# A change to a kernel

A Trainium2 kernel in raw Bass. Each change is traced through the code before it is run; then its result is given, and at the end why.

## The inputs

From the reference program:

~~~python
kernel_name = 'mk_seq_postln_d2_jaxref_r8_1ee4e5'
~~~

The reference program's inputs, by name, type and shape:

~~~text
L0_attn_x: float32 [4, 1024, 128]
L0_attn_W0: float32 [256, 128]
L0_attn_b0: float32 [256]
L0_attn_W1: float32 [256, 128]
L0_attn_b1: float32 [256]
L0_ffn_wg: float32 [8, 128]
L0_ffn_w1: float32 [8, 256, 128]
L0_ffn_w3: float32 [8, 256, 128]
L0_ffn_w2: float32 [8, 128, 256]
L1_attn_Wq: float32 [128, 512]
L1_attn_Wk: float32 [128, 64]
L1_attn_Wv: float32 [128, 64]
L1_attn_Wo: float32 [256, 128]
L1_ffn_gate_w: float32 [8, 128]
L1_ffn_gate_b: float32 [8]
L1_ffn_w1: float32 [8, 128, 256]
L1_ffn_b1: float32 [8, 256]
L1_ffn_w2: float32 [8, 256, 128]
L1_ffn_b2: float32 [8, 128]
~~~

## The kernel

This version passes the check below. Parts that the changes do not touch are left out, as marked.

~~~python
from contextlib import ExitStack
import numpy as np
import concourse.bass as bass
from concourse import mybir
F32 = mybir.dt.float32
F32R = mybir.dt.float32r
ALU = mybir.AluOpType
ACT = mybir.ActivationFunctionType
AX = mybir.AxisListType
P = 128
BATCH = 4
SEQ = 1024
CH = 512
NC = SEQ // CH
NT = SEQ // P
TPC = CH // P
E = 8
HALF = 2
UNITS = NC * E * HALF
LAG = 4
NU, NB, NX = 4, 6, 8
NP = 3
QT = 2
NQ = NT // QT
PAIRS = 5
HEADS, KV, HD = 8, 2, 32
G = HEADS // KV
ROT = HD // 4
RH = ROT // 2
NH = HEADS + KV
QKV = HEADS * HD + 2 * KV * HD
MU = G * TPC * NC
EPS = 1e-5
SCALE = float(HD) ** -0.5
def max_unit(m):
    gc, u = divmod(m, MU)
    g, qc = divmod(gc, NC)
    c, jt = divmod(u, G * TPC)
    return g, jt // TPC, qc * TPC + jt % TPC, c
def summed(k):
    return k // NT * (NT - 1) + k % NT
def unit(n):
    c, eh = divmod(n, E * HALF)
    return c, eh, slice(c * CH, (c + 1) * CH)
def woven(main, side, start, every):
    out, side = [], list(side)
    for n, step in enumerate(main):
        out.append(step)
        if n >= start and (n - start) % every == 0 and side:
            out.append(side.pop(0))
    return out + side
def recurrence_steps():
    out = []
    for k in range(2 * NC):
        out += [("gate", k), ("hidden", k), ("state", k)]
    return out + [("next_x",)] + norm_steps(0) + route_steps(0)
def norm_steps(i):
    out = []
    for c in range(NC):
        out += [("norm_turn", i, c), ("norm_apply", i, c)] + [("norm_back", i, c)] * (i < 3)
    return out
def route_steps(i):
    return [("logits", i), ("choose", i)] + [("weights", i, c) for c in range(NC)]
def first_expert_steps():
    return [("mix0", n) for n in range(UNITS + LAG)]
def second_expert_steps():
    return [("mix1", n) for n in range(UNITS + LAG)]
def project_steps():
    return norm_steps(1) + [("qkv", t) for t in range(NT)] + [("ogate", k) for k in range(KV * NC)]
def head_steps():
    turns = [[("turn_heads", q, n) for n in range(PAIRS)] for q in range(NQ)]
    maxima = [("max", m) for m in range(MU)]
    out = [("stack", 0), ("stack", 1)] + turns[0] + [("stack", 2)] + turns[1] + [("stack", 3)]
    return out + woven(turns[2] + turns[3], maxima[:MU // 2], 0, 1) + maxima[MU // 2:] + [("row", 0)]
def attention_steps():
    out, m = [], MU
    for k in range(KV * NC * NT):
        gc, t = divmod(k, NT)
        for q in range(4):
            if q % 2 == 0:
                out.append(("scores", k, q // 2))
            elif k >= 1 and q == 1:
                out.append(("values", k - 1))
            elif k >= 1:
                out.append(("sum", k - 1))
            for _ in range((2, 1, 2, 1)[q]):
                if gc < KV * NC - 1 and m < MU * (gc + 2):
                    out.append(("max", m))
                    m += 1
        if gc < KV * NC - 1 and t == NT - 2:
            out.append(("row", gc + 1))
        if gc >= 1 and t < 4:
            out.append((("take_out", "denominators", "invert", "gated")[t], gc - 1))
    last = KV * NC - 1
    return out + [("values", KV * NC * NT - 1), ("sum", KV * NC * NT - 1), ("take_out", last)]
def join_steps():
    last = KV * NC - 1
    return [("denominators", last), ("invert", last), ("gated", last)] + [("project_out", c) for c in range(NC)] \
        + norm_steps(2) + route_steps(1)
def last_norm_steps():
    return norm_steps(3) + [("store", c) for c in range(NC)]
def build_network(nc, d, out):
    ctx = ExitStack()
    place = [nc.sbuf_base]
    def sb(name, shape, dt=F32, at=None):
        size = int(np.prod(shape[1:])) * 4
        if at is None:
            place[0] = (place[0] + 31) // 32 * 32
            at, place[0] = place[0], place[0] + size
        t = nc.alloc_sbuf_tensor_at(name, shape, dt, offset=at)
        where[name] = at
        ends.append(at + size)
        return t
    with ctx:
        where, ends = {}, []
        def sem(name):
            return ctx.enter_context(nc.semaphore(name))
        ps = ctx.enter_context(nc.psum_tensor("ps", [P, 8, CH], F32))
# ... lines 119 to 130 left out
        ogate_w = sb("ogate_w", [P, HEADS * HD])
        out_w = sb("out_w", [P, KV, P])
        cos = sb("cos", [P, NT, RH])
        sin = sb("sin", [P, NT, RH])
# ... lines 135 to 155 left out
        wT = [sb(f"wT{i}", [2 * E, SEQ], F32R) for i in range(2)]
        mpart = sb("mpart", [P, KV, G, NT, NC])
        mneg = sb("mneg", [P, KV * NC, G * TPC])
        mrow = sb("mrow", [G * TPC, KV * NC, P], F32R)
        h_last = sb("h_last", [P, 1])
        gT = sb("gT", [P, KV, SEQ])
        rden = sb("rden", [P, TPC, G])
        dsum = sb("dsum", [P, CH])
        val = sb("val", [P, NT, KV * HD])
        qk = sb("qk", [P, NT, NH * HD])
        g_a = sb("g_a", [P, CH], at=where["qk"])
        g_z = sb("g_z", [P, CH], at=where["qk"] + 4 * CH)
        g_s = sb("g_s", [P, CH], at=where["qk"] + 8 * CH)
        hid = sb("hid", [P, SEQ], at=where["qk"] + 12 * CH)
        kT = sb("kT", [3 * HD + 1, KV, SEQ], F32R)
        region = where["kT"]
        qT = sb("qT", [3 * HD + 1, KV * NC, G, CH], F32R)
        stack = sb("stack", [P, 2, QT, NH, 3 * HD], F32R)
        rope = [sb(f"rope{i}", [P, QT, NH, RH]) for i in range(4)]
        prob = [sb(f"prob{n}", [P, G, CH], at=at)
                for n, at in enumerate((where["stack"], where["stack"] + 4 * G * CH, where["xh2"]))]
        psum = [sb(f"psum{n}", [P, 2, CH], at=where[at]) for n, at in enumerate(("xT2", "wT1"))]
        raw = sb("raw", [P, 5, E * 2 * P], at=region)
        e_t = sb("e_t", [P, CH], at=region)
        e_u = sb("e_u", [P, NU, CH], at=region + 4 * CH)
        e_h = sb("e_h", [P, NB, CH], at=region + 4 * CH * (1 + NU))
        e_hh = sb("e_hh", [P, NX, CH], F32R, at=region + 4 * CH * (1 + NU + NB))
        e_hl = sb("e_hl", [P, NX, CH], F32R, at=region + 4 * CH * (1 + NU + NB + NX))
        assert max(ends) <= nc.sbuf_usable_end, (max(ends), nc.sbuf_usable_end)
        RNN, MAXB, OB, SB0 = 4, 0, 2, 5
        DB = (3,) * (KV * NC - 1) + (6,)
        NORM_TURN = {0: 4, 1: 7, 2: 7, 3: 7}
        NORM_BACK = {0: 4, 1: 3, 2: 7}
        ROUTE = {0: 4, 1: 7}
        SPREAD, DOWN, OUTB = 4, 6, 7
        PROJ = (3, 7)
        HEADB = 2
        const_made, vec_const = sem("const_made"), sem("vec_const")
        small_in, raw_in = sem("small_in"), [sem(f"raw_in{n}") for n in range(5)]
        names = [f"norm{i}_{x}" for i in range(4) for x in ("in", "turned", "var", "rstd", "done", "back")]
        names += [f"{x}{i}_made" for i in range(3) for x in ("xh", "xT", "xl")]
        names += [f"route{i}_{x}" for i in range(2) for x in ("mm", "logit", "exp", "weight", "turned", "wT")]
        names += [f"mix{i}_{x}" for i in range(2) for x in ("mm", "act", "h", "hi", "lo", "down")]
        names += """gate_mm gate_made hidden_mm hidden_made gru_state gru_sum vec_step
            hi_made lo_made
            qkv_mm qkv_read rope_done stack_act stack_vec heads_turned headT_made
            ogate_mm ogate_done max_mm max_red max_neg mrow_turned mrow_made mrow_placed
            score_mm prob_made pv_mm pv_read pair_summed third_summed fourth_summed den_mm den_read den_turned rden_made
            rden_mm att_made wo_mm out_stored next_in ones_row""".split()
        s = {n: sem(n) for n in names}
        turn_sems = range(s[names[0]].num, s[names[-1]].num + 1)
        assert len(turn_sems) == len(names)
        raws = [("up0", up_w[0]), ("gate_up", gate_up_w), ("down0", down_w[0]),
                ("up1", up_w[1]), ("down1", down_w[1])]
        PAIR_ORDER = (PAIRS - 1,) + tuple(range(PAIRS - 1))
        def headT(pair, q):
            if pair < G * KV // 2:
                g, j = divmod(2 * pair, G)
                c, half = divmod(q, 2)
                return qT[0:3 * HD, g * NC + c, j:j + 2, half * QT * P:(half + 1) * QT * P]
            return kT[0:3 * HD, :, q * QT * P:(q + 1) * QT * P]
        def turn(steps, b=None, nxt=None):
            held = set(x for st in steps for x in (st[0], st[:2]))
            attention, experts0, experts1 = "scores" in held, "mix0" in held, "mix1" in held
            def ordinal(gc):
                return gc - 1 if gc else (KV * NC - 1 if attention else 0)
            def max_ordinal(m):
                return ordinal(m // MU) * MU + m % MU
            with nc.Block() as block:
                @block.tensor
                def _(pe):
                    def mm3(to, w, k, xhi, xlo, start=True, stop=True):
                        cols = slice(k * P, (k + 1) * P)
                        pe.matmul(to, w[:, 0, cols], xhi, start=start, stop=False)
                        pe.matmul(to, w[:, 1, cols], xhi, start=False, stop=False)
                        return pe.matmul(to, w[:, 0, cols], xlo, start=False, stop=stop)
                    def gate(k):
                        layer, c = divmod(k, NC)
                        if k == 0 and not attention:
                            pe.wait_ge(small_in, SMALL)
                            pe.wait_ge(const_made, 4)
                            pe.wait_ge(vec_const, 3)
                        if k >= 1:
                            pe.wait_ge(s["gru_state"], k)
                        x = (x_seq if layer == 0 else hid)[:, c * CH:(c + 1) * CH]
                        pe.matmul(ps[:, RNN], gru_w[:, layer, 0:P], x, start=True, stop=True)\
                          .then_inc(s["gate_mm"], 1)
                    def hidden(k):
                        layer, c = divmod(k, NC)
                        pe.wait_ge(s["gate_made"], k + 1)
                        x = (x_seq if layer == 0 else hid)[:, c * CH:(c + 1) * CH]
                        pe.matmul(ps[:, RNN], gru_w[:, layer, P:2 * P], x, start=True, stop=True)\
                          .then_inc(s["hidden_mm"], 1)
                    def norm_turn(i, c):
                        pe.wait_ge(s[f"norm{i}_in"], NC if i in (0, 2) else c + 1)
                        if c >= 1:
                            pe.wait_ge(s[f"norm{i}_done"], c)
                            if i in (0, 2):
                                pe.wait_ge(s[f"xT{i}_made"], c)
                        elif i == 1 and experts1:
                            pe.wait_ge(s["route1_wT"], NC)
                        elif i == 3 and "ogate" in held:
                            pe.wait_ge(s["ogate_done"], KV * NC)
                        for t in range(TPC):
                            tok = (c * TPC + t) * P
# ... lines 261 to 263 left out
                    def norm_back(i, c):
                        pe.wait_ge(s[f"norm{i}_done"], c + 1)
                        if c >= 1:
                            pe.wait_ge(s[f"xT{i}_made"], c)
                        for t in range(TPC):
                            mm = pe.transpose(ps[:, NORM_BACK[i], t * P:(t + 1) * P],
                                              x_tok[:, c * TPC + t], ident[:])
                        mm.then_inc(s[f"norm{i}_back"], 1)
                    def logits(i):
                        x = xT[2 * i]
                        pe.wait_ge(s[f"xT{2 * i}_made"], NC)
                        for t in range(NT):
                            mm = pe.matmul(ps[:, ROUTE[i], t * E:(t + 1) * E], x[:, t * P:(t + 1) * P],
                                           route_w[:, i], start=True, stop=True)
                        mm.then_inc(s[f"route{i}_mm"], 1)
                    def weights(i, c):
                        pe.wait_ge(s[f"route{i}_weight"], 1)
                        if c >= 1:
                            pe.wait_ge(s[f"route{i}_wT"], c)
                        for t in range(TPC):
                            mm = pe.transpose(ps[0:2 * E, ROUTE[i], t * P:(t + 1) * P],
                                              wstack[:, c * TPC + t].bitcast(F32), ident[:])
                        mm.then_inc(s[f"route{i}_turned"], 1)
                    def spread(i, n):
                        c, eh, tok = unit(n)
                        m = n // HALF
                        if m >= 2:
                            pe.wait_ge(s[f"mix{i}_h"], 2 * (m - 1))
                        pe.matmul(ps[:, SPREAD + m % 2], pick[:, eh // HALF:eh // HALF + 1].broadcast_to([2 * E, P]),
                                  wT[i][:, tok], start=True, stop=True)
                    def down(i, n):
                        c, eh, tok = unit(n)
                        if eh == 0 and c >= 1:
                            pe.wait_ge(s[f"norm{1 + 2 * i}_in"], c)
                        if n == 0 and i == 0 and attention:
                            pe.wait_ge(s["att_made"], KV * NC)
                        if eh == 0 and i == 1:
                            if c == 0 and experts0:
                                pe.wait_ge(s["norm1_in"], NC)
                            pe.matmul(ps[:, DOWN], down_b[:], wT[1][:, tok].bitcast(F32), start=True, stop=False)
                        pe.wait_ge(s[f"mix{i}_hi"], n + 1)
                        pe.wait_ge(s[f"mix{i}_lo"], n + 1)
                        mm3(ps[:, DOWN], down_w[i], eh, e_hh[:, n % NX], e_hl[:, n % NX],
                            start=i == 0 and eh == 0, stop=eh == E * HALF - 1).then_inc(s[f"mix{i}_down"], 1)
                    def mix0(n):
                        if n == 0:
                            pe.wait_ge(s["route0_wT"], NC)
                            pe.wait_ge(s["xl0_made"], NC)
                            if not attention:
                                pe.wait_ge(s["lo_made"], len(raws))
                        if n == 1 and attention:
                            pe.wait_ge(s["pv_read"], KV * NC)
                        if n < UNITS:
                            c, eh, tok = unit(n)
                            if n % HALF == 0:
                                spread(0, n)
                            if n >= 2:
# ... lines 321 to 341 left out
                    def qkv(t):
                        if t == 0:
                            pe.wait_ge(s["xT1_made"], NC)
                        if t >= 2:
                            pe.wait_ge(s["qkv_read"], t - 1)
                        pe.matmul(ps[:, PROJ[t % 2], 0:QKV], xT[1][:, t * P:(t + 1) * P], qkv_w[:],
                                  start=True, stop=True).then_inc(s["qkv_mm"], 1)
                    def ogate(k):
                        g, c = divmod(k, NC)
                        if k < 2:
                            pe.wait_ge(s["qkv_read"], NT - 1 + k)
                        else:
                            pe.wait_ge(s["ogate_done"], k - 1)
                        pe.matmul(ps[:, PROJ[k % 2]], ogate_w[:, g * P:(g + 1) * P],
                                  xT[1][:, c * CH:(c + 1) * CH], start=True, stop=True).then_inc(s["ogate_mm"], 1)
                    def turn_heads(q, turned):
                        n, pair = q * PAIRS + turned, PAIR_ORDER[turned]
                        if turned == 0:
                            pe.wait_ge(s["stack_act"], 2 * (q + 1))
                            pe.wait_ge(s["stack_vec"], q + 1)
                        if n == 0:
                            pe.wait_ge(s["ogate_done"], KV * NC)
                        if n >= 4:
                            pe.wait_ge(s["headT_made"], n - 3)
                        for j in range(2):
                            for t in range(QT):
                                mm = pe.transpose(ps[0:3 * HD, HEADB + n % 4, (j * QT + t) * P:(j * QT + t + 1) * P],
                                                  stack[:, q % 2, t, 2 * pair + j].bitcast(F32), ident[:])
                        mm.then_inc(s["heads_turned"], 1)
                    def max_(m):
                        g, j, t, c = max_unit(m)
                        n = max_ordinal(m)
                        if m == 0:
                            pe.wait_ge(s["headT_made"], NQ // NC * PAIRS)
                        if m == MU // NC:
                            pe.wait_ge(s["headT_made"], (NQ - 1) * PAIRS + 1)
                        if n >= 2:
                            pe.wait_ge(s["max_red"], n - 1)
                        if m % MU == 0 and ordinal(m // MU) >= 1:
                            pe.wait_ge(s["mrow_made"], ordinal(m // MU))
                        pe.matmul(ps[:, MAXB + m % 2], qT[0:3 * HD, g * NC + t // TPC, j, t % TPC * P:(t % TPC + 1) * P],
                                  kT[0:3 * HD, g, c * CH:(c + 1) * CH], start=True, stop=True)\
                          .then_inc(s["max_mm"], 1)
                    def row(gc):
                        pe.wait_ge(s["max_neg"], ordinal(gc) + 1)
                        pe.transpose(ps[0:G * TPC, MAXB, 0:P], mneg[:, gc], ident[:]).then_inc(s["mrow_turned"], 1)
                    def scores(k, p):
                        gc, t = divmod(k, NT)
                        if t == 0 and p == 0 and gc >= 1:
                            pe.wait_ge(s["mrow_placed"], 16 * (ordinal(gc) + 1))
                        for j in (2 * p, 2 * p + 1):
                            n = k * G + j
                            if n >= 3:
                                pe.wait_ge(s["prob_made"], n - 2)
                            pe.matmul(ps[:, SB0 + n % 3], kT[:, gc // NC, t * P:(t + 1) * P], qT[:, gc, j],
                                      start=True, stop=True).then_inc(s["score_mm"], 1)
                    def values(k):
                        gc, t = divmod(k, NT)
                        g = gc // NC
                        pe.wait_ge(s["prob_made"], G * (k + 1))
                        if t == 0 and gc >= 1:
                            pe.wait_ge(s["pv_read"], gc)
                        for j in range(G):
                            mm = pe.matmul(ps[j * HD:(j + 1) * HD, OB], val[:, t, g * HD:(g + 1) * HD],
                                           prob[k % NP][:, j], start=t == 0, stop=t == NT - 1)
                        mm.then_inc(s["pv_mm"], 1)
                    def denominators(gc):
                        for x in ("pair", "third", "fourth"):
                            pe.wait_ge(s[f"{x}_summed"], (NT - 1) * (gc + 1))
                        if gc >= 1:
                            pe.wait_ge(s["att_made"], gc)
                        for j in range(G):
                            mm = pe.matmul(ps[j * HD:(j + 1) * HD, DB[gc]], ones[:], psum[j // 2][:, j % 2],
                                           start=True, stop=True)
                        mm.then_inc(s["den_mm"], 1)
                    def invert(gc):
                        pe.wait_ge(s["den_read"], gc + 1)
                        for t in range(TPC):
                            mm = pe.transpose(ps[:, DB[gc], t * P:(t + 1) * P], dsum[:, t * P:(t + 1) * P], ident[:])
                        mm.then_inc(s["den_turned"], 1)
                    def gated(gc):
                        pe.wait_ge(s["rden_made"], gc + 1)
                        for t in range(TPC):
                            for j in range(G):
                                mm = pe.matmul(ps[j * HD:(j + 1) * HD, DB[gc], t * P:(t + 1) * P],
                                               rden[:, t, j:j + 1].broadcast_to([P, HD]), ident[:], start=True, stop=True)
                        mm.then_inc(s["rden_mm"], 1)
                    def project_out(c):
                        pe.wait_ge(s["att_made"], KV * NC)
                        if c >= 1:
                            pe.wait_ge(s["norm2_in"], c)
                        for g in range(KV):
                            mm = pe.matmul(ps[:, OUTB], out_w[:, g], gT[:, g, c * CH:(c + 1) * CH],
                                           start=g == 0, stop=g == KV - 1)
                        mm.then_inc(s["wo_mm"], 1)
                    own = dict(gate=gate, hidden=hidden, norm_turn=norm_turn, norm_back=norm_back, logits=logits,
                               weights=weights, mix0=mix0, mix1=mix1, qkv=qkv, ogate=ogate, turn_heads=turn_heads,
                               max=max_, row=row, scores=scores, values=values, denominators=denominators,
                               invert=invert, gated=gated, project_out=project_out)
                    for name, *which in steps:
                        if name in own:
                            own[name](*which)
                @block.scalar
                def _(act):
                    def split(n):
                        act.wait_ge(raw_in[n], 16)
                        act.activation(raws[n][1][:, 0], raw[:, n], ACT.Copy).then_inc(s["hi_made"], 1)
                    def gate(k):
                        layer = k // NC
                        act.wait_ge(s["gate_mm"], k + 1)
                        act.activation(g_z[:], ps[:, RNN], ACT.Tanh, scale=0.5, bias=gru_hb[:, layer, 0:1])\
                           .then_inc(s["gate_made"], 1)
                    def hidden(k):
                        layer = k // NC
                        act.wait_ge(s["hidden_mm"], k + 1)
                        act.activation(g_s[:], ps[:, RNN], ACT.Tanh, scale=0.5, bias=gru_hb[:, layer, 1:2])\
                           .then_inc(s["hidden_made"], 1)
                    def norm_back(i, c):
                        tok = slice(c * CH, (c + 1) * CH)
                        act.wait_ge(s[f"norm{i}_back"], c + 1)
                        if i != 1:
                            act.activation(xh[i][:, tok], ps[:, NORM_BACK[i]], ACT.Copy).then_inc(s[f"xh{i}_made"], 1)
                        act.activation(xT[i][:, tok], ps[:, NORM_BACK[i]], ACT.Copy).then_inc(s[f"xT{i}_made"], 1)
                    def choose(i):
                        act.wait_ge(s[f"route{i}_logit"], 1)
                        act.activation(r8[1][:], r8[0][:], ACT.Exp).then_inc(s[f"route{i}_exp"], 1)
                    def weights(i, c):
                        act.wait_ge(s[f"route{i}_turned"], c + 1)
                        act.activation(wT[i][:, c * CH:(c + 1) * CH], ps[0:2 * E, ROUTE[i]], ACT.Copy)\
                           .then_inc(s[f"route{i}_wT"], 1)
                    def hi(i, n):
                        act.wait_ge(s[f"mix{i}_h"], n + 1)
                        if n >= NX:
                            act.wait_ge(s[f"mix{i}_down"], n - NX + 1)
                        act.activation(e_hh[:, n % NX], e_h[:, n % NB], ACT.Copy).then_inc(s[f"mix{i}_hi"], 1)
                    def mix0(n):
                        if n < UNITS:
                            act.wait_ge(s["mix0_mm"], n + 1)
                            if n >= NU:
                                act.wait_ge(s["mix0_h"], n - NU + 1)
                            act.activation(e_u[:, n % NU], ps[:, 2 * (n % 2)], ACT.Silu).then_inc(s["mix0_act"], 1)
                        if 1 <= n <= UNITS:
                            hi(0, n - 1)
                    def mix1(n):
                        if n == 0 and experts0:
                            act.wait_ge(s["mix0_down"], UNITS)
                        if n < UNITS:
# ... lines 489 to 496 left out
                    def qkv(t):
                        act.wait_ge(s["qkv_mm"], t + 1)
                        act.activation(qk[:, t], ps[:, PROJ[t % 2], 0:NH * HD], ACT.Copy)
                        act.activation(val[:, t], ps[:, PROJ[t % 2], NH * HD:QKV], ACT.Copy).then_inc(s["qkv_read"], 1)
                    def ogate(k):
                        g, c = divmod(k, NC)
                        act.wait_ge(s["ogate_mm"], k + 1)
                        act.activation(gT[:, g, c * CH:(c + 1) * CH], ps[:, PROJ[k % 2]], ACT.Silu)\
                           .then_inc(s["ogate_done"], 1)
                    def stack_(q):
                        if q == 0:
                            act.wait_ge(s["mix1_down" if experts1 else "mix0_down"], UNITS)
                        act.wait_ge(s["rope_done"], q + 1)
                        if q >= 2:
                            act.wait_ge(s["heads_turned"], PAIRS * (q - 1))
                        x = qk[:, q * QT:(q + 1) * QT].rearrange("p t (h f) -> p t h f", f=HD)
                        act.activation(stack[:, q % 2, :, :, 0:HD], x, ACT.Copy).then_inc(s["stack_act"], 1)
                        act.activation(stack[:, q % 2, :, 0:HEADS, 2 * HD:3 * HD], x[:, :, 0:HEADS], ACT.Copy)
                        act.activation(stack[:, q % 2, :, HEADS:NH, HD:2 * HD], x[:, :, HEADS:NH], ACT.Copy)\
                           .then_inc(s["stack_act"], 1)
                    def turn_heads(q, turned):
                        n = q * PAIRS + turned
                        act.wait_ge(s["heads_turned"], n + 1)
                        got = ps[0:3 * HD, HEADB + n % 4].rearrange("p (j t) -> p j t", j=2)
                        act.activation(headT(PAIR_ORDER[turned], q), got, ACT.Copy).then_inc(s["headT_made"], 1)
                    def scores(k, p):
                        for j in (2 * p, 2 * p + 1):
                            act.wait_ge(s["score_mm"], k * G + j + 1)
                            if k >= NP:
                                act.wait_ge(s["pv_mm"], k - NP + 1)
                                act.wait_ge(s[("pair_summed", "pair_summed", "third_summed", "fourth_summed")[j]],
                                            summed(k - NP) + ((k - NP) % NT == 0))
                            act.activation(prob[k % NP][:, j], ps[:, SB0 + (k * G + j) % 3], ACT.Exp, scale=SCALE)\
                               .then_inc(s["prob_made"], 1)
                    def denominators(gc):
                        act.wait_ge(s["den_mm"], gc + 1)
                        if gc >= 1:
                            act.wait_ge(s["den_turned"], gc)
                        act.activation(dsum[:], ps[:, DB[gc]], ACT.Copy).then_inc(s["den_read"], 1)
                    own = dict(split=split, gate=gate, hidden=hidden, norm_back=norm_back, choose=choose,
                               weights=weights, mix0=mix0, mix1=mix1, qkv=qkv, ogate=ogate, stack=stack_,
                               turn_heads=turn_heads, scores=scores, denominators=denominators)
                    for name, *which in steps:
                        if name in own:
                            own[name](*which)
                @block.vector
                def _(vec):
                    chain = [0]
                    def then(ins):
                        chain[0] += 1
                        ins.then_inc(s["vec_step"], 1)
                        vec.wait_ge(s["vec_step"], chain[0])
                    def split(n):
                        vec.wait_ge(s["hi_made"], n + 1)
                        w = raws[n][1]
                        vec.tensor_tensor(w[:, 1], raw[:, n], w[:, 0].bitcast(F32), ALU.subtract)\
                           .then_inc(s["lo_made"], 1)
                    def state(k):
# ... lines 555 to 562 left out
                        to = (hid if layer == 0 else resid)[:, c * CH:(c + 1) * CH]
                        first = 1.0 if c == 0 else hid[:, c * CH - 1:c * CH] if layer == 0 else h_last[:]
                        vec.tensor_tensor_scan(to, g_a[:], g_z[:], first, ALU.mult, ALU.add)\
                           .then_inc(s["gru_state"], 1)
# ... lines 567 to 572 left out
                    def norm_turn(i, c):
# ... lines 574 to 582 left out
                        then(last)
                        vec.tensor_scalar(var_eps[:, cs], mv[:, cs, 1], EPS, None, ALU.add)\
                           .then_inc(s[f"norm{i}_var"], 1)
                    def norm_apply(i, c):
                        vec.wait_ge(s[f"norm{i}_rstd"], c + 1)
                        tile = [ps[:, NORM_TURN[i], t * P:(t + 1) * P] for t in range(TPC)]
                        to = out_tok if i == 3 else x_tok
                        for t in range(TPC * c, TPC * (c + 1)):
                            last = vec.tensor_scalar(to[:, t], tile[t % TPC], mv[:, t, 0:1], rstd[:, t:t + 1],
                                                     ALU.subtract, ALU.mult)
                        last.then_inc(s[f"norm{i}_done"], 1)
                    def norm_back(i, c):
                        if i == 1:
                            return
                        tok = slice(c * CH, (c + 1) * CH)
                        vec.wait_ge(s[f"xT{i}_made"], c + 1)
                        vec.tensor_tensor(xl[i][:, tok], xT[i][:, tok], xh[i][:, tok].bitcast(F32), ALU.subtract)\
                           .then_inc(s[f"xl{i}_made"], 1)
                    def over(x):
                        return x.rearrange("p (t e) -> p t e", e=1).broadcast_to([P, NT, E])
                    def logits(i):
                        lg, pr, mx = r8[0][:], r8[2][:], r1[0][:]
                        vec.wait_ge(s[f"route{i}_mm"], 1)
                        got = ps[:, ROUTE[i], 0:NT * E].rearrange("p (t e) -> p t e", e=E)
                        if i == 0:
                            then(vec.tensor_copy(pr, got))
                        else:
                            bias = route_b[:].rearrange("p (t e) -> p t e", t=1).broadcast_to([P, NT, E])
                            then(vec.tensor_tensor(pr, got, bias, ALU.add))
                        then(vec.tensor_reduce(mx, pr, AX.X, ALU.max))
                        vec.tensor_tensor(lg, pr, over(mx), ALU.subtract).then_inc(s[f"route{i}_logit"], 1)
                    def choose(i):
                        ex, pr, eq, oh1, oh2 = (r[:] for r in r8[1:])
                        sm, m1, v, m2, tmp = (r[:] for r in r1[1:])
                        vec.wait_ge(s[f"route{i}_exp"], 1)
                        then(vec.tensor_reduce(sm, ex, AX.X, ALU.add))
                        then(vec.reciprocal(tmp, sm))
                        then(vec.tensor_tensor(pr, ex, over(tmp), ALU.mult))
                        ranks = rank[:].rearrange("p (t e) -> p t e", t=1).broadcast_to([P, NT, E])
                        def first_of(x, m, oh):
                            then(vec.tensor_reduce(m, x, AX.X, ALU.max))
                            then(vec.tensor_tensor(eq, x, over(m), ALU.is_equal))
                            then(vec.tensor_tensor(eq, eq, ranks, ALU.mult))
                            then(vec.tensor_reduce(v, eq, AX.X, ALU.max))
                            then(vec.tensor_tensor(oh, eq, over(v), ALU.is_equal))
                        first_of(pr, m1, oh1)
# ... lines 629 to 632 left out
                        if i == 0:
                            then(vec.tensor_tensor(sm, m1, m2, ALU.add))
                            then(vec.reciprocal(tmp, sm))
                            then(vec.tensor_tensor(pr, pr, over(tmp), ALU.mult))
                        elif ("logits", 0) in held:
                            vec.wait_ge(s["route0_turned"], NC)
                        then(vec.tensor_copy(wstack[:, :, 0:E], pr))
                        vec.tensor_tensor(wstack[:, :, E:2 * E], pr, wstack[:, :, 0:E].bitcast(F32),
                                          ALU.subtract).then_inc(s[f"route{i}_weight"], 1)
                    def add_down(i, n):
                        c, eh, tok = unit(n)
                        if eh == E * HALF - 1:
                            if i == 0 and ("norm_turn", 2) in held:
                                vec.wait_ge(s["norm2_turned"], NC)
                            if i == 1 and ("norm_turn", 1) in held:
                                vec.wait_ge(s["norm1_turned"], NC)
                            vec.wait_ge(s[f"mix{i}_down"], n + 1)
                            vec.tensor_tensor(resid[:, tok], xT[2 * i][:, tok], ps[:, DOWN], ALU.add)\
                               .then_inc(s[f"norm{1 + 2 * i}_in"], 1)
                    def mix0(n):
                        if n < UNITS:
                            vec.wait_ge(s["mix0_act"], n + 1)
                            then(vec.tensor_tensor(e_t[:], e_u[:, n % NU], ps[:, SPREAD + n // HALF % 2], ALU.mult))
                            if n >= NB:
                                vec.wait_ge(s["mix0_lo"], n - NB + 1)
                            vec.tensor_tensor(e_h[:, n % NB], e_t[:], ps[:, 2 * (n % 2) + 1], ALU.mult)\
                               .then_inc(s["mix0_h"], 1)
                            vec.wait_ge(s["mix0_h"], n + 1)
                        if n >= LAG:
                            add_down(0, n - LAG)
                    def mix1(n):
                        if n == 0 and experts0:
                            vec.wait_ge(s["mix0_lo"], UNITS)
                        if n < UNITS:
# ... lines 667 to 673 left out
                    def stack_(q):
                        cs = slice(q * QT, (q + 1) * QT)
                        vec.wait_ge(s["qkv_read"], QT * (q + 1))
                        if q == 0:
                            vec.wait_ge(s["mix1_down" if experts1 else "mix0_down"], UNITS)
                        if q >= 2:
                            vec.wait_ge(s["heads_turned"], PAIRS * (q - 1))
                        x = qk[:, cs].rearrange("p t (h f) -> p t h f", f=HD)
                        x1, x2 = x[:, :, :, 0:RH], x[:, :, :, RH:ROT]
                        co, si = (w[:, cs].rearrange("p t (h f) -> p t h f", h=1)
                                  .broadcast_to([P, QT, NH, RH]) for w in (cos, sin))
                        x1c, x2s, x2c, x1s = (r[:] for r in rope)
                        vec.tensor_tensor(x1c, x1, co, ALU.mult)
                        vec.tensor_tensor(x2s, x2, si, ALU.mult)
                        vec.tensor_tensor(x2c, x2, co, ALU.mult)
                        then(vec.tensor_tensor(x1s, x1, si, ALU.mult))
                        vec.tensor_tensor(x1, x1c, x2s, ALU.subtract)
                        vec.tensor_tensor(x2, x2c, x1s, ALU.add).then_inc(s["rope_done"], 1)
                        vec.wait_ge(s["rope_done"], q + 1)
                        vec.wait_ge(s["stack_act"], 2 * q + 1)
                        to = stack[:, q % 2]
                        qs, ks = slice(0, HEADS), slice(HEADS, NH)
                        hi = to[:, :, :, 0:HD].bitcast(F32)
                        vec.tensor_tensor(to[:, :, qs, HD:2 * HD], x[:, :, qs], hi[:, :, qs], ALU.subtract)
                        vec.tensor_tensor(to[:, :, ks, 2 * HD:3 * HD], x[:, :, ks], hi[:, :, ks], ALU.subtract)\
                           .then_inc(s["stack_vec"], 1)
                    def max_(m):
                        g, j, t, c = max_unit(m)
                        vec.wait_ge(s["max_mm"], max_ordinal(m) + 1)
                        vec.tensor_reduce(mpart[:, g, j, t, c:c + 1], ps[:, MAXB + m % 2], AX.X, ALU.max)\
                           .then_inc(s["max_red"], 1)
                    def row(gc):
                        n = ordinal(gc)
                        vec.wait_ge(s["max_red"], (n + 1) * MU)
                        vec.tensor_reduce(mneg[:, gc].rearrange("p (j t) -> p j t", j=G),
                                          mpart[:, gc // NC, :, gc % NC * TPC:(gc % NC + 1) * TPC],
                                          AX.X, ALU.max, negate=True).then_inc(s["max_neg"], 1)
                        vec.wait_ge(s["mrow_turned"], n + 1)
                        vec.tensor_copy(mrow[:, gc], ps[0:G * TPC, MAXB, 0:P]).then_inc(s["mrow_made"], 1)
                    def sum_(k):
                        gc, t = divmod(k, NT)
                        if t == 0:
                            return
                        vec.wait_ge(s["prob_made"], G * (k + 1))
                        if t == 1 and gc >= 1:
                            vec.wait_ge(s["den_mm"], gc)
                        if t >= 2:
                            vec.wait_ge(s["fourth_summed"], summed(k) - 1)
                        to = psum[1][:, 1]
                        vec.tensor_tensor(to, to if t >= 2 else prob[(k - 1) % NP][:, 3], prob[k % NP][:, 3], ALU.add)\
                           .then_inc(s["fourth_summed"], 1)
                    def take_out(gc):
                        g, c = divmod(gc, NC)
                        to = gT[:, g, c * CH:(c + 1) * CH]
                        vec.wait_ge(s["pv_mm"], NT * (gc + 1))
                        vec.tensor_tensor(to, to, ps[:, OB], ALU.mult).then_inc(s["pv_read"], 1)
                    def invert(gc):
                        vec.wait_ge(s["den_turned"], gc + 1)
                        one_of_head = ps[:, DB[gc]].rearrange("p (t j f) -> p t j f", t=TPC, j=G)[:, :, :, 0]
                        vec.reciprocal(rden[:], one_of_head).then_inc(s["rden_made"], 1)
                    def gated(gc):
                        g, c = divmod(gc, NC)
                        to = gT[:, g, c * CH:(c + 1) * CH]
                        vec.wait_ge(s["rden_mm"], gc + 1)
                        vec.wait_ge(s["pv_read"], gc + 1)
                        vec.tensor_tensor(to, to, ps[:, DB[gc]], ALU.mult).then_inc(s["att_made"], 1)
                    def project_out(c):
                        tok = slice(c * CH, (c + 1) * CH)
                        vec.wait_ge(s["wo_mm"], c + 1)
                        vec.tensor_tensor(resid[:, tok], xT[1][:, tok], ps[:, OUTB], ALU.add)\
                           .then_inc(s["norm2_in"], 1)
                    own = dict(split=split, state=state, norm_turn=norm_turn, norm_apply=norm_apply,
                               norm_back=norm_back, logits=logits, choose=choose, mix0=mix0, mix1=mix1, stack=stack_,
                               max=max_, row=row, sum=sum_, take_out=take_out, invert=invert,
                               gated=gated, project_out=project_out)
                    for name, *which in steps:
                        if name in own:
                            own[name](*which)
                @block.gpsimd
                def _(pool):
                    def norm_turn(i, c):
                        cs = slice(TPC * c, TPC * (c + 1))
                        pool.wait_ge(s[f"norm{i}_var"], c + 1)
                        pool.tensor_tensor(rstd[:, cs], var_eps[:, cs], minus_half[:], ALU.pow)\
                            .then_inc(s[f"norm{i}_rstd"], 1)
                    def sum_(k):
                        gc, t = divmod(k, NT)
                        if t == 0:
                            return
                        if t == 1 and gc >= 1:
                            pool.wait_ge(s["den_mm"], gc)
                        for name, heads, to in (("pair", slice(0, 2), psum[0][:]), ("third", slice(2, 3), psum[1][:, 0:1])):
                            pool.wait_ge(s["prob_made"], G * k + heads.stop)
                            if t >= 2:
                                pool.wait_ge(s[f"{name}_summed"], summed(k) - 1)
                            pool.tensor_tensor(to, to if t >= 2 else prob[(k - 1) % NP][:, heads],
                                               prob[k % NP][:, heads], ALU.add).then_inc(s[f"{name}_summed"], 1)
                    def lo(i, n):
                        pool.wait_ge(s[f"mix{i}_hi"], n + 1)
                        if n >= NX:
                            pool.wait_ge(s[f"mix{i}_down"], n - NX + 1)
                        pool.tensor_tensor(e_hl[:, n % NX], e_h[:, n % NB], e_hh[:, n % NX].bitcast(F32),
                                           ALU.subtract).then_inc(s[f"mix{i}_lo"], 1)
                    def mix0(n):
                        if 1 <= n <= UNITS:
                            lo(0, n - 1)
                    def mix1(n):
                        if n == 1 and experts0:
                            pool.wait_ge(s["mix0_down"], UNITS)
                        if 1 <= n <= UNITS:
                            lo(1, n - 1)
                    def stack_(q):
                        if q == 0:
                            pool.wait_ge(s["mix1_down" if experts1 else "mix0_down"], UNITS)
                            pool.wait_ge(s["norm1_rstd"], NC)
                            pool.memset(kT[3 * HD:3 * HD + 1].bitcast(F32), 1.0).then_inc(s["ones_row"], 1)
                            pool.wait_ge(s["ones_row"], 1)
                    own = dict(norm_turn=norm_turn, mix0=mix0, mix1=mix1, stack=stack_, sum=sum_)
                    for name, *which in steps:
                        if name in own:
                            own[name](*which)
                @block.sync
                def _(sp):
                    def next_x():
                        sp.wait_ge(s["norm0_in"], NC)
                        sp.dma_start(x_seq[:], d["xT"][nxt]).then_inc(s["next_in"], 16)
                    def row(gc):
                        sp.wait_ge(s["mrow_made"], ordinal(gc) + 1)
                        sp.dma_start(qT[3 * HD:3 * HD + 1, gc].bitcast(F32), mrow[:, gc].bitcast(F32))\
                          .then_inc(s["mrow_placed"], 16)
                    def store(c):
                        sp.wait_ge(s["norm3_done"], c + 1)
                        sp.dma_start(out[b, c], out_tok[:, c * TPC:(c + 1) * TPC]).then_inc(s["out_stored"], 16)
                    own = dict(next_x=next_x, row=row, store=store)
                    for name, *which in steps:
                        if name in own:
                            own[name](*which)
                    rows = sum(st[0] == "row" for st in steps)
                    sp.wait_ge(s["mrow_placed"], 16 * rows)
                    if ("store", 0) in steps:
                        sp.wait_ge(s["out_stored"], 16 * NC)
                    if ("next_x",) in steps:
                        sp.wait_ge(s["next_in"], 16)
        def clear():
            with nc.Block() as block:
                @block.sync
                def _(sp):
                    sp.sem_clear(turn_sems)
# ... lines 822 to 825 left out
        SMALL = 16 * len(small)
        with nc.Block() as block:
            @block.sync
            def _(sp):
                for to, of in small:
                    sp.dma_start(to, of).then_inc(small_in, 16)
                for n in range(0, len(raws)):
                    sp.dma_start(raw[:, n], d[raws[n][0]]).then_inc(raw_in[n], 16)
            @block.vector
            def _(vec):
                vec.memset(ones[:], 1.0)
                vec.memset(minus_half[:], -0.5)
                for e in range(E):
                    last = vec.memset(rank[:, e:e + 1], float(E - e))
                last.then_inc(vec_const, 1)
                vec.wait_ge(const_made, 4)
                vec.tensor_copy(pick[:], pick_f[:]).then_inc(vec_const, 1)
                vec.wait_ge(small_in, SMALL)
                vec.tensor_scalar(gru_hb[:], gru_b[:], 0.5, None, ALU.mult)
                vec.tensor_scalar(gru_w[:, 1], gru_w[:, 1], 0.5, None, ALU.mult).then_inc(vec_const, 1)
            @block.gpsimd
            def _(pool):
                pool.memset(ident[:], 0.0).then_inc(const_made, 1)
                pool.memset(pick_f[:], 0.0).then_inc(const_made, 1)
                pool.wait_ge(const_made, 2)
                pool.affine_select(out=ident[:], in_=ident[:], compare_op=ALU.not_equal, fill=1.0,
                                   base=0, pattern=[[-1, P]], channel_multiplier=1)
                pool.affine_select(out=pick_f[:], in_=pick_f[:], compare_op=ALU.not_equal, fill=1.0,
                                   base=0, pattern=[[-1, E]], channel_multiplier=1).then_inc(const_made, 1)
                pool.wait_ge(const_made, 3)
                pool.affine_select(out=pick_f[:], in_=pick_f[:], compare_op=ALU.not_equal, fill=1.0,
                                   base=-E, pattern=[[-1, E]], channel_multiplier=1).then_inc(const_made, 1)
        splits = [("split", n) for n in range(len(raws))]
        side = woven(recurrence_steps(), splits, 2, 2)
        turn(side + first_expert_steps() + project_steps() + head_steps(), nxt=1)
        clear()
        beside_c = woven(attention_steps(), recurrence_steps(), 24, 8)
        join = join_steps()
        beside_d = woven(woven(first_expert_steps(), join[:3], 0, 1), join[3:], 8, 2)
        beside_e = woven(second_expert_steps(), project_steps(), 0, 2)
        beside_h = woven(head_steps(), last_norm_steps(), 3, 3)
        with nc.Fori(0, BATCH - 1) as b:
            turn(beside_c + beside_d + beside_e + beside_h, b=b, nxt=(b + 2) % BATCH)
            clear()
        turn(attention_steps() + join_steps() + second_expert_steps() + last_norm_steps(), b=BATCH - 1)
def rotary_table():
    inv = (1.0 / np.float32(10000.0) ** (np.arange(0, ROT, 2, dtype=np.float32) / np.float32(ROT)))
    freqs = np.arange(SEQ, dtype=np.float32)[:, None] * inv.astype(np.float32)[None, :]
    split = lambda a: np.ascontiguousarray(a.astype(np.float32).reshape(NT, P, RH).transpose(1, 0, 2))
    return split(np.cos(freqs)), split(np.sin(freqs))
def lay_out(a):
    t = np.ascontiguousarray
    cos, sin = rotary_table()
    by_partition = lambda w: t(w.reshape(-1, HALF, P, P).transpose(2, 0, 1, 3).reshape(P, -1))
    wq, wk, wv = a["L1_attn_Wq"], a["L1_attn_Wk"], a["L1_attn_Wv"]
    return {
        "xT": t(a["L0_attn_x"].transpose(0, 2, 1)),
        "gru_w": t(np.stack([a["L0_attn_W0"].T, a["L0_attn_W1"].T], 1)),
        "gru_b": t(np.stack([a["L0_attn_b0"].reshape(2, P).T, a["L0_attn_b1"].reshape(2, P).T], 1)),
        "route_w": t(np.stack([a["L0_ffn_wg"].T, a["L1_ffn_gate_w"].T], 1)),
        "route_b": t(np.repeat(a["L1_ffn_gate_b"][None], P, 0)),
        "up0": t(a["L0_ffn_w1"].transpose(2, 0, 1).reshape(P, -1)),
        "gate_up": t(a["L0_ffn_w3"].transpose(2, 0, 1).reshape(P, -1)),
# ... lines 889 to 894 left out
        "ogate_w": t(wq[:, HEADS * HD:]),
        "out_w": t(a["L1_attn_Wo"].reshape(KV, P, P).transpose(1, 0, 2)),
        "cos": cos,
        "sin": sin,
    }
def kernel(**inputs):
    import concourse.bacc as _bacc
    from concourse.bass_utils import run_bass_kernel_spmd as _run
    arrays = lay_out({k: np.asarray(v) for k, v in inputs.items()})
    nc = _bacc.Bacc("TRN2", target_bir_lowering=False, num_devices=1, dynamic_dma_scratch_size=1024)
    ins = {k: nc.dram_tensor(f"in_{k}", v.shape, mybir.dt.from_np(v.dtype), kind="ExternalInput").ap()
           for k, v in arrays.items()}
    out = nc.dram_tensor("out", (BATCH, SEQ, P), F32, kind="ExternalOutput").ap()
    build_network(nc, ins, out.rearrange("b (c t p) f -> b c p t f", c=NC, t=TPC))
    r = _run(nc, [{f"in_{k}": v for k, v in arrays.items()}], core_ids=[0])
    return r.results[0]["out"]
~~~

## The check

Each version is built for the chip and then run in the instruction-level simulator with its race detector on. The run must end, and the outputs must be finite and agree with the reference within bounds. A version can fail by a data race, a semaphore race, a deadlock, NaN or inf, wrong values, a read of memory that it has not written, or a refusal by the build. The simulator fills memory that was never written with NaN and refuses most reads of bytes that still belong to an earlier tile. The race detector takes semaphore waits and drains, with what follows from them, as order. Queue order serves between TensorE's matmuls and transposes, except in the row-tile case below; on another engine it does not order a compute instruction's write after an earlier compute instruction's read, whatever the distance. It also counts as data races, when nothing orders them, two engines on one PSUM bank and 32-partition quadrant, reads included; two matmuls from different row tiles of one tiling mode into one bank and quadrant; and two Pool instructions in which different Q7 cores both read or both write the same 16 partitions, the cores being counted from each operand's start partition. A wait on an engine's compute instruction covers its earlier compute instructions. Most reads of SBUF or PSUM bytes last written under another tensor's name are refused, padding included.

## Change 1, to the kernel above

~~~diff
--- before.py
+++ after.py
@@ -183,7 +183,7 @@
         e_hl = sb("e_hl", [P, NX, CH], F32R, at=region + 4 * CH * (1 + NU + NB + NX))
         assert max(ends) <= nc.sbuf_usable_end, (max(ends), nc.sbuf_usable_end)
         RNN, MAXB, OB, SB0 = 4, 0, 2, 5
-        DB = (3,) * (KV * NC - 1) + (6,)
+        DB = (3,) * (KV * NC - 1) + (7,)
         NORM_TURN = {0: 4, 1: 7, 2: 7, 3: 7}
         NORM_BACK = {0: 4, 1: 3, 2: 7}
         ROUTE = {0: 4, 1: 7}
@@ -221,6 +221,25 @@
                 return gc - 1 if gc else (KV * NC - 1 if attention else 0)
             def max_ordinal(m):
                 return ordinal(m // MU) * MU + m % MU
+            max_bank, before = {}, {}
+            last_in, third, reader = {0: 0, 1: 0}, None, {}
+            den_after = {}
+            for name, *which in steps:
+                if name == "stack":
+                    third = 6
+                elif name == "scores" or (name == "gated" and which[0] < KV * NC - 1):
+                    third = 3
+                elif name == "denominators":
+                    den_after[which[0]] = last_in.get(3, 0)
+                    third = None
+                if name == "scores" and 1 <= which[0] % NT <= 3 and which[0] >= NT:
+                    third = None
+                if name == "max":
+                    banks = (0, 1) if third is None else (0, 1, third)
+                    m = which[0]
+                    max_bank[m] = min(banks, key=lambda x: last_in.get(x, 0))
+                    before[m] = last_in.get(max_bank[m], 0)
+                    last_in[max_bank[m]] = max_ordinal(m) + 1
             with nc.Block() as block:
                 @block.tensor
                 def _(pe):
@@ -295,8 +314,6 @@
                         c, eh, tok = unit(n)
                         if eh == 0 and c >= 1:
                             pe.wait_ge(s[f"norm{1 + 2 * i}_in"], c)
-                        if n == 0 and i == 0 and attention:
-                            pe.wait_ge(s["att_made"], KV * NC)
                         if eh == 0 and i == 1:
                             if c == 0 and experts0:
                                 pe.wait_ge(s["norm1_in"], NC)
@@ -375,11 +392,13 @@
                             pe.wait_ge(s["headT_made"], NQ // NC * PAIRS)
                         if m == MU // NC:
                             pe.wait_ge(s["headT_made"], (NQ - 1) * PAIRS + 1)
-                        if n >= 2:
-                            pe.wait_ge(s["max_red"], n - 1)
+                        if before[m]:
+                            pe.wait_ge(s["max_red"], before[m])
+                        if max_bank[m] == 3 and m >= 2 * MU:
+                            pe.wait_ge(s["att_made"], m // MU - 1)
                         if m % MU == 0 and ordinal(m // MU) >= 1:
                             pe.wait_ge(s["mrow_made"], ordinal(m // MU))
-                        pe.matmul(ps[:, MAXB + m % 2], qT[0:3 * HD, g * NC + t // TPC, j, t % TPC * P:(t % TPC + 1) * P],
+                        pe.matmul(ps[:, max_bank[m]], qT[0:3 * HD, g * NC + t // TPC, j, t % TPC * P:(t % TPC + 1) * P],
                                   kT[0:3 * HD, g, c * CH:(c + 1) * CH], start=True, stop=True)\
                           .then_inc(s["max_mm"], 1)
                     def row(gc):
@@ -410,6 +429,8 @@
                             pe.wait_ge(s[f"{x}_summed"], (NT - 1) * (gc + 1))
                         if gc >= 1:
                             pe.wait_ge(s["att_made"], gc)
+                        if den_after[gc]:
+                            pe.wait_ge(s["max_red"], den_after[gc])
                         for j in range(G):
                             mm = pe.matmul(ps[j * HD:(j + 1) * HD, DB[gc]], ones[:], psum[j // 2][:, j % 2],
                                            start=True, stop=True)
@@ -700,7 +721,7 @@
                     def max_(m):
                         g, j, t, c = max_unit(m)
                         vec.wait_ge(s["max_mm"], max_ordinal(m) + 1)
-                        vec.tensor_reduce(mpart[:, g, j, t, c:c + 1], ps[:, MAXB + m % 2], AX.X, ALU.max)\
+                        vec.tensor_reduce(mpart[:, g, j, t, c:c + 1], ps[:, max_bank[m]], AX.X, ALU.max)\
                            .then_inc(s["max_red"], 1)
                     def row(gc):
                         n = ordinal(gc)
@@ -860,8 +881,7 @@
         turn(side + first_expert_steps() + project_steps() + head_steps(), nxt=1)
         clear()
         beside_c = woven(attention_steps(), recurrence_steps(), 24, 8)
-        join = join_steps()
-        beside_d = woven(woven(first_expert_steps(), join[:3], 0, 1), join[3:], 8, 2)
+        beside_d = woven(first_expert_steps(), join_steps(), 2, 2)
         beside_e = woven(second_expert_steps(), project_steps(), 0, 2)
         beside_h = woven(head_steps(), last_norm_steps(), 3, 3)
         with nc.Fori(0, BATCH - 1) as b:
~~~

### Trace

1. The hunks, in order.
 a. `DB` last entry goes 6 -> 7: PSUM bank of the last denominators/invert/gated.
 b. A table builder in `turn`: `max_bank`, `before`, `last_in`, `third`, `den_after`; banks 0, 1 and a third (6 or 3). `reader` is unused.
 c. `down` loses the wait `att_made >= 4` at n == 0.
 d. PE `max_`: waits `max_red >= before[m]`, and for bank 3 with `m >= 2 * MU` waits `att_made >= m // MU - 1`; writes `max_bank[m]`.
 e. PE `denominators`: new wait `max_red >= den_after[gc]`.
 f. Vector `max_` reads `max_bank[m]`.
 g. `beside_d` becomes one weave of the join steps at start 2, every 2.

2. Hunk a. Scores use banks 5, 6, 7 (`SB0 + n % 3`). Can denominators(3) overwrite bank 7 while an Exp reads it? It waits for `fourth_summed >= 28`, and the last of those adds waited for `prob_made >= 128`, so every Exp is done. mix0 has up/gate in banks 0 to 3, `SPREAD` in 4 and 5, `DOWN` in 6, so bank 7 is free of it. `OUTB` is 7 too, but project_out waits `att_made >= 4`, which follows the read of bank 7 in gated(3). Closed.

3. Hunk c. The removed wait kept down off bank 6 while the last denominators used it; that user is now in bank 7. Does bank 6 still hold unread scores? PE `values(31)` waited `prob_made >= 128`, earlier in the same queue. Closed.

4. Hunk g. The new order is mix0 0, 1, 2, denominators, mix0 3, 4, invert, 5, 6, gated, 7, 8, project_out(0). The expert buffers overlay kT, qT and stack. kT takes 8192 B, qT 32768 B, so prob0 is at region + 40960 to 49152 and prob1 runs to 57344. `e_hl` starts at region + 2048 * 21 = 43008, so its slots 0 to 2 lie on prob0 and slots 3 to 6 on prob1. Can Pool's lo(0..2) overwrite prob0 under a sum? The sum of k = 30 reads prob0; Pool at k = 31 waits `pair_summed` and `third_summed >= 27`, and Vector waits `fourth_summed >= 27`, then feeds `mix0_h` and so `mix0_hi`. Closed for slots 0 to 2.
 For slots 3 onward, lo(3) needs `mix0_hi >= 4`, hence `mix0_mm >= 4`. That matmul follows PE's denominators(3), which waited for all three sums at 28. Closed. The inner part of mix0 is partly left out; the printed producer chain suffices here.

5. Hunk b and d in head steps. `stack` sets third to 6. In the prologue `last_in` is {0:0, 1:0}: m = 0 -> bank 0, m = 1 -> bank 1, m = 2 -> bank 6, then rotation, with `before` equal to n - 2. In the loop turn m = 0 has n = 96, and bank 6 has no entry, so it takes bank 6 with before = 0 and no `max_red` wait. Is Vector's last add_down still reading bank 6? m = 0 waits `headT_made >= 10`, which follows PE's turns, which waited `stack_vec`; Vector issued stack_ after add_down, and a wait on an engine's compute instruction covers its earlier compute instructions. `HEADB` spans 2 to 5 and norm 3 uses 7. Closed. Hunk f uses the same table, so writer and reader agree.

6. Hunk b in attention, group 0. MU = 4 * 4 * 2 = 32. `attention_steps` starts m at 32, and scores(0, 0) sets third = 3. For m = 32, 33, 34, 35, n is 0, 1, 2, 3 and the banks are 0, 1, 3, 0. In general bank index is n % 3 over (0, 1, 3). With six maxima per k and the limit m < 64 while gc = 0, the group ends during k = 5 with m = 63, n = 31, bank 1. Then last_in is bank 0: 31, bank 1: 32, bank 3: 30. In group 0 no m reaches 64, so no `att_made` wait occurs. Each write waits for its bank's previous reduction, for example m = 35 waits `max_red >= 1`. Row(1) waits `max_neg >= 1`. Good so far.

7. Group 1, first trip. k = 8 has gc = 1, t = 0. Step scores(8, 0) matches `name == "scores"`, so third = 3; the following test needs `1 <= which[0] % NT`, and 8 % 8 = 0 leaves it at 3. Two max steps follow, m = 64 and 65. For m = 64 the least `last_in` is bank 3 with 30, so max_bank[64] = 3 and before = 30.
 PE executes `wait_ge(max_red, 30)`, which passes, then `if max_bank[m] == 3 and m >= 2 * MU`: 64 >= 64 holds. The wait is `att_made >= 64 // 32 - 1 = 1`.
 Who raises `att_made` to 1? Only Vector `gated(0)`, after `rden_mm >= 1`. `rden_mm` is raised only by PE `gated(0)`. In the list, gated(gc - 1) is appended for t == 3 of gc = 1, that is after k = 11; denominators(0) stands after k = 9 and invert(0) after k = 10. All lie behind m = 64 in the PE instruction stream.

8. Does something rescue it? Could the weave of recurrence steps move gated earlier? `woven` keeps the main order, and no recurrence step changes `third`. Could `att_made` hold an old value? `clear()` clears the whole range of turn semaphores after the prologue, and the prologue contains no gated step. Could m = 64 be issued in group 0? The limit `m < MU * (gc + 2)` is 64 there. Even with another rotation phase, k = 8 issues six maxima over three banks, so bank 3 would be met. The PE sequencer stays on a wait that only its own later instructions can lead to satisfying.

9. Hunk e. den_after[0] would be the last bank 3 user before denominators(0), and its `max_red` wait can be met by Vector. It adds no cycle of its own, but PE never arrives there.

10. Weighing. The bank move, the dropped wait, the new weave and bank 6 close on printed waits. The wait on `att_made` is right for maxima after gated(gc - 1), but at t = 0 of group 1 it demands a value that depends on a step, PE `gated(0)`, three k later on the same queue. This is met in the first loop turn on every schedule, and no race shows up before it. The forecast is a hang: PE stands at m = 64, and Vector, Scalar and Pool then starve behind it.

Verdict before the run: it deadlocks (chance of passing: 3 in 100).

### Result

The version deadlocked.

~~~text
DeadlockException: Deadlock detected!
simulate(): machine quiescent with 12 timeline(s) still parked — deadlock:
  Core 0: PE waits for DVE, DVE waits for PE.
  The program has branches, so an instruction said to be still to come may never run.
  Core 0: PE is stuck at I-2038 (EventSemaphore, just before kernel.py:401): att_made (Sem201) is 0 and must be >= 1. DVE I-4877 (TensorTensor, kernel.py:760) would add 1, but comes 48 instructions after I-4788, where DVE is stuck; 7 more instructions would add to it.
  Core 0: DVE is stuck at I-4788 (TensorReduce, kernel.py:724): max_mm (Sem183) is 32 and must be >= 33. PE I-1867 (Matmult, kernel.py:401) adds 1 on each pass of its loop, and PE is stuck in that loop at I-2038; 223 more instructions would add to it.
  Core 0: ACT is stuck at I-3815 (EventSemaphore, just before kernel.py:550): score_mm (Sem189) is 34 and must be >= 35. PE I-1865 (Matm
~~~

## Trying a fix

Step 7 found it: PE I-2038 is m = 64, waiting for `att_made` 1 at 0; DVE I-4788, its reduction, has `max_mm` 32 and needs 33. The wait must count only `gated` steps already passed in the list: 0 here, gc after gated(gc - 1).

~~~diff
--- before.py
+++ after.py
@@ -223,7 +223,10 @@
                 return ordinal(m // MU) * MU + m % MU
             max_bank, before = {}, {}
-            last_in, third, reader = {0: 0, 1: 0}, None, {}
+            last_in, third = {0: 0, 1: 0}, None
+            att_before, gated_seen = {}, 0
             den_after = {}
             for name, *which in steps:
+                if name == "gated":
+                    gated_seen += 1
                 if name == "stack":
                     third = 6
@@ -240,4 +243,5 @@
                     max_bank[m] = min(banks, key=lambda x: last_in.get(x, 0))
                     before[m] = last_in.get(max_bank[m], 0)
+                    att_before[m] = gated_seen if max_bank[m] == 3 else 0
                     last_in[max_bank[m]] = max_ordinal(m) + 1
             with nc.Block() as block:
@@ -395,6 +399,6 @@
                         if before[m]:
                             pe.wait_ge(s["max_red"], before[m])
-                        if max_bank[m] == 3 and m >= 2 * MU:
-                            pe.wait_ge(s["att_made"], m // MU - 1)
+                        if att_before[m]:
+                            pe.wait_ge(s["att_made"], att_before[m])
                         if m % MU == 0 and ordinal(m // MU) >= 1:
                             pe.wait_ge(s["mrow_made"], ordinal(m // MU))
~~~

Each bank 3 maximum now waits for gated steps already behind it, so no wait points forward, and `den_after` guards the denominators. The new weave runs for the first time: norm_turn(2, 1) stands just before mix0(19), where Vector needs `norm2_turned` 2. `e_hl` starts at region + 38912, so slots 5 to 7 lie on prob1, still behind the denominators. The left-out mix0 lines remain the main risk. Chance of passing: 85 in 100.

The patched version passed the check.

The pass confirms that the prologue, the loop turns and the last turn all end with right values; the patched version was not run on a chip. It cures the fault: each bank 3 threshold counts only `gated` steps already listed. Nothing of the change is given up, and bank 3 still serves at t = 0. No run tested bank 7, the dropped wait or the new weave alone. The raise of `norm2_turned`, on which the try's point about `norm_turn(2, 1)` rests, stands in left-out lines; only the pass bears it out.

## Why change 1 failed

The deciding rule, from the code, is that a wait in a queue must be fed by something that does not itself depend on later steps of that queue. Before the change, maxima alternated between banks 0 and 1 and did not wait for `att_made`. A chip would hang too: the Trainium skill's page on debugging hangs names unsatisfiable semaphore waits as a cause. Not run there.

The trace in hindsight. The forecast was right, and step 7 decided it. Step 4 has a slip: `1 + NU + NB + NX` is 1 + 4 + 6 + 8 = 19, not 21, so `e_hl` starts at region + 38912. Slot 0 lies on qT, slots 1 to 4 on prob0 and slots 5 to 7 on prob1. The closure survives: the sum counts of 27 cover prob0, and the `mix0_mm` chain behind the denominators covers slots 5 to 7. For slot 0, the score matmuls that read qT stand in PE's queue before the matmul that raises `mix0_mm`, on which lo(0) depends. That chain leans on lines of `mix0` that are partly left out. The hang itself does not test steps 2 to 4 or the loop-turn part of step 5, which concern later places; the prologue's head steps, the other part of step 5, had run before it. The patched version keeps bank 7, the dropped wait and the new weave, and it passes the simulator, so these closures stand as far as the check goes.

To carry over. When a shared PSUM bank is handed out by a table built over the step list, check each new wait's threshold against how many producing steps stand earlier in that list, especially at the first step of a group, where a formula in the group index can run ahead of them. A threshold that counts a producer standing later in the list deadlocks only if that producer depends, as here, on a step behind the wait in the waiting queue.
